# First full version of the embedding, selective-scan and FP6 feed-forward tower: raw five-engine pipeline over sixteen groups of four sequences

A Trainium2 kernel in raw Bass, reviewed for correctness before it was run.

## The reference

~~~python
import numpy as np
import jax
import jax.numpy as jnp
def _softmax(x, axis=-1):
    return jax.nn.softmax(x, axis=axis)
def _gelu(x):
    return jax.nn.gelu(x, approximate=True)
def _silu(x):
    return jax.nn.silu(x)
def _sigmoid(x):
    return jax.nn.sigmoid(x)
def _layernorm(x, axis=-1, eps=1e-05):
    m = jnp.mean(x, axis=axis, keepdims=True)
    v = jnp.var(x, axis=axis, keepdims=True)
    return (x - m) / jnp.sqrt(v + eps)
def _scatter_add(tgt, idx, src, axis=0):
    return tgt.at[idx].add(src)
def _segment_sum(src, seg, n):
    return jax.ops.segment_sum(src, seg, n)
kernel_name = 'mk_lm_tower_d1_tok_ids1024_r4_b8a3a0'
def setup_inputs(seed: int=0):
    np.random.seed(seed)
    _w = jnp.asarray
    def _rec_inputs():
        import jax
        import jax.numpy as jnp
        _rk = jax.random.key(seed)
        x = jax.random.randint(jax.random.fold_in(_rk, 1), (64, 128), 0, 31983, jnp.int32)
        return x
    x = _rec_inputs()
    def _L0_tok_setup():
        import jax, jax.numpy as jnp
        import numpy as np
        VOCAB = 8000
        FEATURES = 256
        key = jax.random.key(seed)
        k1, k2 = jax.random.split(key)
        input_ids = jax.random.randint(k1, (2, 512), 0, VOCAB, dtype=jnp.int32)
        embedding = jax.random.normal(k2, (VOCAB, FEATURES), dtype=jnp.float32) * 0.02
        return {'input_ids': input_ids, 'embedding': embedding}
    _L0_tok_all = _L0_tok_setup()
    _L0_tok_in = {k: v for k, v in _L0_tok_all.items() if k in ('embedding',)}
    del _L0_tok_all
    def _L0_attn_setup():
        import jax, jax.numpy as jnp
        import numpy as np
        D_MODEL = 256
        D_STATE = 16
        D_CONV = 4
        D_INNER = 2 * D_MODEL
        BATCH = 2
        SEQ = 256
        def _ssm_forward(x, W_in, conv_w, conv_b, W_xproj, W_dt, b_dt, A_log, D, W_out):
            Bsz, L, _ = x.shape
            xz = x @ W_in
            x_inner, z = jnp.split(xz, 2, axis=-1)
            xp = jnp.pad(x_inner, ((0, 0), (D_CONV - 1, 0), (0, 0)))
            x_conv = conv_b + sum((xp[:, k:k + L, :] * conv_w[:, k] for k in range(D_CONV)))
            x_conv = jax.nn.silu(x_conv)
            x_dbl = x_conv @ W_xproj
            delta, Bm, Cm = jnp.split(x_dbl, [D_INNER, D_INNER + D_STATE], axis=-1)
            delta = jax.nn.softplus(delta @ W_dt + b_dt)
            A = -jnp.exp(A_log)
            def step(state, inp):
                x_t, d_t, B_t, C_t = inp
                decay = jnp.exp(d_t[:, :, None] * A)
                state = decay * state + B_t[:, None, :] * x_t[:, :, None]
                y_t = jnp.sum(state * C_t[:, None, :], axis=-1) + x_t * D
                return (state, y_t)
            init = jnp.zeros((Bsz, D_INNER, D_STATE), x.dtype)
            xs = (jnp.swapaxes(x_conv, 0, 1), jnp.swapaxes(delta, 0, 1), jnp.swapaxes(Bm, 0, 1), jnp.swapaxes(Cm, 0, 1))
            _, ys = jax.lax.scan(step, init, xs)
            y = jnp.swapaxes(ys, 0, 1) * jax.nn.silu(z)
            return y @ W_out
        key = jax.random.key(seed)
        ks = jax.random.split(key, 8)
        s = 0.02
        f32 = jnp.float32
        return {'x': jax.random.normal(ks[0], (BATCH, SEQ, D_MODEL), f32), 'W_in': jax.random.normal(ks[1], (D_MODEL, 2 * D_INNER), f32) * s, 'conv_w': jax.random.normal(ks[2], (D_INNER, D_CONV), f32) * s, 'conv_b': jnp.zeros((D_INNER,), f32), 'W_xproj': jax.random.normal(ks[3], (D_INNER, D_INNER + 2 * D_STATE), f32) * s, 'W_dt': jax.random.normal(ks[4], (D_INNER, D_INNER), f32) * s, 'b_dt': jnp.zeros((D_INNER,), f32), 'A_log': jnp.log(jax.random.uniform(ks[5], (D_INNER, D_STATE), f32, 0.0001, 1.0)), 'D': jnp.ones((D_INNER,), f32), 'W_out': jax.random.normal(ks[6], (D_INNER, D_MODEL), f32) * s}
    _L0_attn_all = _L0_attn_setup()
    _L0_attn_in = {k: v for k, v in _L0_attn_all.items() if k in ('W_in', 'conv_w', 'conv_b', 'W_xproj', 'W_dt', 'b_dt', 'A_log', 'D', 'W_out')}
    del _L0_attn_all
    def _L0_ffn_setup():
        import jax, jax.numpy as jnp
        import numpy as np
        BLOCK_SIZE = 32
        FP6_E2M3_MAX = 7.5
        def _build_fp6_e2m3_grid():
            vals = set()
            for bits in range(64):
                s = bits >> 5 & 1
                e = bits >> 3 & 3
                m = bits & 7
                v = m / 8.0 if e == 0 else (1.0 + m / 8.0) * 2.0 ** (e - 1)
                vals.add(-v if s else v)
            return np.array(sorted(vals), dtype=np.float32)
        _GRID = jnp.asarray(_build_fp6_e2m3_grid())
        def _nearest_on_grid(x, grid):
            idx = jnp.clip(jnp.searchsorted(grid, x), 0, grid.shape[0] - 1)
            idx_lo = jnp.maximum(idx - 1, 0)
            v_hi = grid[idx]
            v_lo = grid[idx_lo]
            return jnp.where(jnp.abs(x - v_lo) <= jnp.abs(x - v_hi), v_lo, v_hi)
        def _mx_quantize(t, eps=1e-30):
            rows, K = t.shape
            blocks = t.reshape(rows, K // BLOCK_SIZE, BLOCK_SIZE)
            scales = jnp.maximum(jnp.max(jnp.abs(blocks), axis=-1) / FP6_E2M3_MAX, eps)
            q = _nearest_on_grid(blocks / scales[..., None], _GRID)
            return (q, scales)
        key = jax.random.key(seed)
        k1, k2, k3 = jax.random.split(key, 3)
        x = jax.random.normal(k1, (8, 2048, 256), dtype=jnp.float32)
        weight = jax.random.normal(k2, (256, 256), dtype=jnp.float32) * 0.02
        bias = jax.random.normal(k3, (256,), dtype=jnp.float32) * 0.02
        return {'x': x, 'weight': weight, 'bias': bias}
    _L0_ffn_all = _L0_ffn_setup()
    _L0_ffn_in = {k: v for k, v in _L0_ffn_all.items() if k in ('weight', 'bias')}
    del _L0_ffn_all
    return {'x': x, 'L0_tok_embedding': _L0_tok_in['embedding'], 'L0_attn_W_in': _L0_attn_in['W_in'], 'L0_attn_conv_w': _L0_attn_in['conv_w'], 'L0_attn_conv_b': _L0_attn_in['conv_b'], 'L0_attn_W_xproj': _L0_attn_in['W_xproj'], 'L0_attn_W_dt': _L0_attn_in['W_dt'], 'L0_attn_b_dt': _L0_attn_in['b_dt'], 'L0_attn_A_log': _L0_attn_in['A_log'], 'L0_attn_D': _L0_attn_in['D'], 'L0_attn_W_out': _L0_attn_in['W_out'], 'L0_ffn_weight': _L0_ffn_in['weight'], 'L0_ffn_bias': _L0_ffn_in['bias']}
def reference(x, L0_tok_embedding, L0_attn_W_in, L0_attn_conv_w, L0_attn_conv_b, L0_attn_W_xproj, L0_attn_W_dt, L0_attn_b_dt, L0_attn_A_log, L0_attn_D, L0_attn_W_out, L0_ffn_weight, L0_ffn_bias):
    import jax
    import jax.numpy as jnp
    def _L0_tok_ref(input_ids, embedding):
        import jax, jax.numpy as jnp
        import numpy as np
        VOCAB = 8000
        FEATURES = 256
        iota = jax.lax.iota(jnp.int32, VOCAB)
        one_hot = (input_ids[..., None] == iota).astype(embedding.dtype)
        return jnp.dot(one_hot, embedding)
    def _L0_attn_ref(x, W_in, conv_w, conv_b, W_xproj, W_dt, b_dt, A_log, D, W_out):
        import jax, jax.numpy as jnp
        import numpy as np
        D_MODEL = 256
        D_STATE = 16
        D_CONV = 4
        D_INNER = 2 * D_MODEL
        BATCH = 2
        SEQ = 256
        def _ssm_forward(x, W_in, conv_w, conv_b, W_xproj, W_dt, b_dt, A_log, D, W_out):
            Bsz, L, _ = x.shape
            xz = x @ W_in
            x_inner, z = jnp.split(xz, 2, axis=-1)
            xp = jnp.pad(x_inner, ((0, 0), (D_CONV - 1, 0), (0, 0)))
            x_conv = conv_b + sum((xp[:, k:k + L, :] * conv_w[:, k] for k in range(D_CONV)))
            x_conv = jax.nn.silu(x_conv)
            x_dbl = x_conv @ W_xproj
            delta, Bm, Cm = jnp.split(x_dbl, [D_INNER, D_INNER + D_STATE], axis=-1)
            delta = jax.nn.softplus(delta @ W_dt + b_dt)
            A = -jnp.exp(A_log)
            def step(state, inp):
                x_t, d_t, B_t, C_t = inp
                decay = jnp.exp(d_t[:, :, None] * A)
                state = decay * state + B_t[:, None, :] * x_t[:, :, None]
                y_t = jnp.sum(state * C_t[:, None, :], axis=-1) + x_t * D
                return (state, y_t)
            init = jnp.zeros((Bsz, D_INNER, D_STATE), x.dtype)
            xs = (jnp.swapaxes(x_conv, 0, 1), jnp.swapaxes(delta, 0, 1), jnp.swapaxes(Bm, 0, 1), jnp.swapaxes(Cm, 0, 1))
            _, ys = jax.lax.scan(step, init, xs)
            y = jnp.swapaxes(ys, 0, 1) * jax.nn.silu(z)
            return y @ W_out
        return _ssm_forward(x, W_in, conv_w, conv_b, W_xproj, W_dt, b_dt, A_log, D, W_out)
    def _L0_ffn_ref(x, weight, bias):
        import jax, jax.numpy as jnp
        import numpy as np
        BLOCK_SIZE = 32
        FP6_E2M3_MAX = 7.5
        def _build_fp6_e2m3_grid():
            vals = set()
            for bits in range(64):
                s = bits >> 5 & 1
                e = bits >> 3 & 3
                m = bits & 7
                v = m / 8.0 if e == 0 else (1.0 + m / 8.0) * 2.0 ** (e - 1)
                vals.add(-v if s else v)
            return np.array(sorted(vals), dtype=np.float32)
        _GRID = jnp.asarray(_build_fp6_e2m3_grid())
        def _nearest_on_grid(x, grid):
            idx = jnp.clip(jnp.searchsorted(grid, x), 0, grid.shape[0] - 1)
            idx_lo = jnp.maximum(idx - 1, 0)
            v_hi = grid[idx]
            v_lo = grid[idx_lo]
            return jnp.where(jnp.abs(x - v_lo) <= jnp.abs(x - v_hi), v_lo, v_hi)
        def _mx_quantize(t, eps=1e-30):
            rows, K = t.shape
            blocks = t.reshape(rows, K // BLOCK_SIZE, BLOCK_SIZE)
            scales = jnp.maximum(jnp.max(jnp.abs(blocks), axis=-1) / FP6_E2M3_MAX, eps)
            q = _nearest_on_grid(blocks / scales[..., None], _GRID)
            return (q, scales)
        batch_shape = x.shape[:-1]
        in_features = x.shape[-1]
        x2 = x.astype(jnp.float32).reshape(-1, in_features)
        w2 = weight.astype(jnp.float32)
        xq, xs = _mx_quantize(x2)
        wq, ws = _mx_quantize(w2)
        xd = (xq * xs[..., None]).reshape(x2.shape)
        wd = (wq * ws[..., None]).reshape(w2.shape)
        out = xd @ wd.T + bias
        return out.reshape(*batch_shape, -1)
    h = _L0_tok_ref(x, L0_tok_embedding)
    h = h + _L0_attn_ref(_layernorm(h, axis=-1), L0_attn_W_in, L0_attn_conv_w, L0_attn_conv_b, L0_attn_W_xproj, L0_attn_W_dt, L0_attn_b_dt, L0_attn_A_log, L0_attn_D, L0_attn_W_out)
    h = h + _L0_ffn_ref(_layernorm(h, axis=-1), L0_ffn_weight, L0_ffn_bias)
    return h
_drawn_inputs = setup_inputs
def setup_inputs(seed=0):
    import zlib
    import numpy as np
    out = dict(_drawn_inputs(seed))
    spreads = {'L0_attn_conv_b': (0.0, 0.1), 'L0_attn_b_dt': (0.0, 0.8), 'L0_attn_D': (1.0, 0.2)}
    factors = {'L0_attn_W_xproj': 4.555, 'L0_attn_W_dt': 8.0, 'L0_attn_A_log': 4.897}
    for name, (base, spread) in spreads.items():
        noise = np.random.default_rng([zlib.crc32(name.encode()), seed]).standard_normal(out[name].shape)
        drawn = base * np.exp(spread * noise) if base else spread * noise
        out[name] = jnp.asarray(drawn.astype(out[name].dtype))
    for name, factor in factors.items():
        out[name] = (out[name] * factor).astype(out[name].dtype)
    return out
~~~

## The kernel

A first version; none has passed the check yet.

The kernel computes the whole tower in one launch: an embedding gather that leaves out-of-vocabulary rows at zero, layer norm, the Mamba block, a second layer norm, and an FP6 block-quantized linear layer with both residuals. Four sequences of 128 tokens make a 512-column group. Within group g the sixteen state steps run while group g+1 is projected and group g-1 goes through output projection and FFN. Each scan covers all channel tiles and sequences in one instruction by holding the decay at zero at every sequence start. B and C are split into three bf16 parts and broadcast by selector matmuls, and `W_xproj`'s delta columns are folded with `W_dt` into one weight.

~~~python
import numpy as np
import concourse.bass as bass
from concourse import mybir
from contextlib import ExitStack
def mamba_fp6_tower(nc, ids, emb, w_in, conv_w, conv_b, w_bc3, w_xd_t, w_dt, b_dt, a_log, d_skip,
                    w_out, w_ffn, bias_ffn, spill, out):
    fp32 = mybir.dt.float32
    bf16 = mybir.dt.bfloat16
    i32 = mybir.dt.int32
    ALU = mybir.AluOpType
    ACT = mybir.ActivationFunctionType
    AX = mybir.AxisListType
    P = 128
    BATCH, L = out.shape[0], out.shape[1]
    DM = out.shape[2]
    VOCAB = emb.shape[0]
    KT = DM // P
    DT = w_in.shape[2] // (2 * P)
    DI = DT * P
    NS = a_log.shape[2]
    TAPS = conv_w.shape[2]
    NB = 4
    T = NB * L
    G = BATCH // NB
    BLK = 32
    NBLK = DM // BLK
    FP6_MAX = 7.5
    TINY = 1e-30
    LN_EPS = 1e-5
    PARTS = 3
    BC = 2 * NS
    ROUND = 1.5 * 2.0 ** 20
    EXPONENT = 0x7F800000
    DEC_RING, BX_RING, CH_RING, CB_RING = 2, 4, 2, 2
    LAG = 3
    ctx = ExitStack()
    with ctx:
        def sb(name, shape, dt=fp32):
            return ctx.enter_context(nc.sbuf_tensor(name, shape, dt))
        def pb(name, shape, dt=fp32):
            return ctx.enter_context(nc.psum_tensor(name, shape, dt))
        def sem(name):
            return ctx.enter_context(nc.semaphore(name))
        ids_sb = sb("ids_sb", [P, BATCH], i32)
        ids_now = sb("ids_now", [P, NB], i32)
        w_in_sb = sb("w_in_sb", [P, KT, 2 * DI])
        w_eff = sb("w_eff", [P, DT, DI])
        w_bc_sb = sb("w_bc_sb", [P, DT, PARTS * BC])
        w_out_sb = sb("w_out_sb", [P, DT, DM])
        w_ffn_t = sb("w_ffn_t", [P, KT, DM])
        conv_w_sb = sb("conv_w_sb", [P, DT, TAPS])
        conv_b_sb = sb("conv_b_sb", [P, DT])
        b_dt_sb = sb("b_dt_sb", [P, DT])
        a_neg = sb("a_neg", [P, DT, NS])
        d_sb = sb("d_sb", [P, DT])
        bias_sb = sb("bias_sb", [P, DM])
        ident = sb("ident", [P, P])
        pick = sb("pick", [PARTS * BC, BC, P], bf16)
        neg_half = sb("neg_half", [P, NB])
        ln_eps = sb("ln_eps", [P, NB])
        zero = sb("zero", [P, 1])
        held = sb("held", [P, 2])
        e = sb("e", [P, NB, DM])
        x_hat = sb("x_hat", [P, NB, DM])
        x_t = sb("x_t", [P, KT, T])
        cv = sb("cv", [P, DT, T])
        xc = sb("xc", [P, 2, DT, T])
        sz = sb("sz", [P, 2, DT, T])
        delta = sb("delta", [P, 2, DT, T])
        bc_parts = sb("bc_parts", [PARTS * BC, 2, T], bf16)
        bc_rest = sb("bc_rest", [PARTS * BC, T])
        dec = sb("dec", [P, DEC_RING, DT, T])
        bx = sb("bx", [P, BX_RING, DT, T])
        ch = sb("ch", [P, CH_RING, DT, T])
        cb = sb("cb", [P, CB_RING, T])
        yg = sb("yg", [P, DT, T])
        h = sb("h", [P, NB, DM])
        x2 = sb("x2", [P, NB, DM])
        v = sb("v", [P, NB, DM])
        c = sb("c", [P, NB, DM])
        xd_t = sb("xd_t", [P, KT, T])
        st1 = sb("st1", [P, NB, 6])
        mv1 = sb("mv1", [P, NB, 2])
        ve1 = sb("ve1", [P, NB])
        rs1 = sb("rs1", [P, NB])
        st2 = sb("st2", [P, NB, 6])
        mv2 = sb("mv2", [P, NB, 2])
        ve2 = sb("ve2", [P, NB])
        rs2 = sb("rs2", [P, NB])
        amax = sb("amax", [P, NB * NBLK])
        scale = sb("scale", [P, NB * NBLK])
        inv = sb("inv", [P, NB * NBLK])
        y_ps = pb("y_ps", [P, DT, T])
        b_ps = pb("b_ps", [P, T])
        c_ps = pb("c_ps", [P, T])
        pj = [pb(f"pj{k}", [P, T]) for k in range(2)]
        w_xd_t_sb = bx[:, 0, :, :]
        w_dt_sb = bx[:, 1, :, :]
        wf = bx[:, 2, 0, 0:KT * DM].rearrange("p (a k) -> p a k", a=KT)
        wv = bx[:, 2, 1, 0:KT * DM].rearrange("p (a k) -> p a k", a=KT)
        wc = bx[:, 2, 2, 0:KT * DM].rearrange("p (a k) -> p a k", a=KT)
        loaded = sem("loaded")
        filled = sem("filled")
        consts_ready = sem("consts_ready")
        w_eff_ready = sem("w_eff_ready")
        w_eff_copied = sem("w_eff_copied")
        a_exp = sem("a_exp")
        wq = sem("wq")
        w_ffn_turned = sem("w_ffn_turned")
        w_ffn_copied = sem("w_ffn_copied")
        e_cleared = sem("e_cleared")
        e_gathered = sem("e_gathered")
        spilled = sem("spilled")
        h_loaded = sem("h_loaded")
        out_stored = sem("out_stored")
        ln1_stats = sem("ln1_stats")
        ln1_mean = sem("ln1_mean")
        ln1_var = sem("ln1_var")
        ln1_rstd = sem("ln1_rstd")
        ln1_done = sem("ln1_done")
        xt_ready = sem("xt_ready")
        xt_copied = sem("xt_copied")
        xi_ready = sem("xi_ready")
        tap_done = sem("tap_done")
        conv_step = sem("conv_step")
        conv_done = sem("conv_done")
        xc_ready = sem("xc_ready")
        z_ready = sem("z_ready")
        sz_ready = sem("sz_ready")
        bc_ready = sem("bc_ready")
        part1 = sem("part1")
        rest1 = sem("rest1")
        part2 = sem("part2")
        rest2 = sem("rest2")
        part3 = sem("part3")
        parts_ready = sem("parts_ready")
        u_ready = sem("u_ready")
        u_used = sem("u_used")
        sp_exp = sem("sp_exp")
        sp_ln = sem("sp_ln")
        delta_ready = sem("delta_ready")
        b_bcast = sem("b_bcast")
        c_bcast = sem("c_bcast")
        c_copied = sem("c_copied")
        decay_ready = sem("decay_ready")
        bx_done = sem("bx_done")
        scanned = sem("scanned")
        weighted = sem("weighted")
        y_summed = sem("y_summed")
        y_read = sem("y_read")
        gated = sem("gated")
        o_ready = sem("o_ready")
        o_added = sem("o_added")
        ln2_stats = sem("ln2_stats")
        ln2_mean = sem("ln2_mean")
        ln2_var = sem("ln2_var")
        ln2_rstd = sem("ln2_rstd")
        ln2_done = sem("ln2_done")
        h_biased = sem("h_biased")
        q_amax = sem("q_amax")
        q_scale = sem("q_scale")
        q_inv = sem("q_inv")
        q_scaled = sem("q_scaled")
        q_exp = sem("q_exp")
        q_step = sem("q_step")
        q_up = sem("q_up")
        q_grid = sem("q_grid")
        xd_ready = sem("xd_ready")
        t2_ready = sem("t2_ready")
        t2_copied = sem("t2_copied")
        f_ready = sem("f_ready")
        f_added = sem("f_added")
        ALL_LOADED = 16 * 13
        block = ctx.enter_context(nc.Block())
        def seq(ap):
            return ap.rearrange("p (b t) -> p b t", b=NB)
        def over_dt(ap):
            return ap.unsqueeze(1).broadcast_to([P, DT, T])
        def over_blk(ap, n):
            return ap.unsqueeze(2).broadcast_to([P, n, BLK])
        def blocks(ap):
            return ap.rearrange("p a (k s) -> p (a k) s", s=BLK)
        def groups(eng, body):
            body(0, 0, False, True)
            with eng.Fori(0, (G - 2) // 2) as i:
                body(2 * i + 1, 1, True, True)
                body(2 * i + 2, 0, True, True)
            body(G - 1, (G - 1) % 2, True, False)
        @block.sync
        def _(sp):
            for dst, src in ((ids_sb[:, :], ids), (w_in_sb[:, :, :], w_in), (conv_w_sb[:, :, :], conv_w),
                             (conv_b_sb[:, :], conv_b), (w_xd_t_sb, w_xd_t), (w_dt_sb, w_dt),
                             (w_bc_sb[:, :, :], w_bc3), (b_dt_sb[:, :], b_dt), (a_neg[:, :, :], a_log),
                             (d_sb[:, :], d_skip), (w_out_sb[:, :, :], w_out), (wf, w_ffn),
                             (bias_sb[:, :], bias_ffn.partition_broadcast(P))):
                sp.dma_start(dst, src).then_inc(loaded, 16)
            def spill_rows(g):
                sp.wait_ge(e_gathered, 16 * NB * (g + 1))
                sp.dma_start(spill[g, :, :], e[:, :, :].rearrange("p b m -> p (b m)")).then_inc(spilled, 16)
            def load_residual(g, first):
                sp.wait_ge(spilled, 16 * (g + 1))
                if not first:
                    sp.wait_ge(out_stored, 16 * g)
                sp.dma_start(h[:, :, :].rearrange("p b m -> p (b m)"), spill[g, :, :]).then_inc(h_loaded, 16)
            def store_out(g):
                sp.wait_ge(f_added, 2 * (g + 1))
                sp.dma_start(out.rearrange("(g b) t m -> g t b m", b=NB)[g], h[:, :, :]).then_inc(out_stored, 16)
            spill_rows(0)
            spill_rows(1)
            load_residual(0, True)
            spill_rows(2)
            store_out(0)
            with sp.Fori(0, G - 3) as i:
                load_residual(i + 1, False)
                spill_rows(i + 3)
                store_out(i + 1)
            load_residual(G - 2, False)
            store_out(G - 2)
            load_residual(G - 1, False)
            store_out(G - 1)
            sp.wait_ge(out_stored, 16 * G)
        @block.gpsimd
        def _(pool):
            pool.memset(ident[:, :], 0.0).then_inc(filled, 1)
            pool.memset(pick[:, :, :], 0.0).then_inc(filled, 1)
            pool.memset(dec[:, :, :, :].rearrange("p r d (b t) -> p (r d b) t", b=NB)[:, :, 0:1], 0.0)\
                .then_inc(consts_ready, 1)
            pool.memset(neg_half[:, :], -0.5).then_inc(consts_ready, 1)
            pool.memset(ln_eps[:, :], LN_EPS).then_inc(consts_ready, 1)
            pool.memset(zero[:, :], 0.0).then_inc(consts_ready, 1)
            pool.wait_ge(filled, 2)
            pool.affine_select(out=ident[:, :], in_=ident[:, :], compare_op=ALU.not_equal, fill=1.0, base=0,
                               pattern=[[-1, P]], channel_multiplier=1).then_inc(consts_ready, 1)
            for r in range(PARTS):
                if r:
                    pool.wait_ge(filled, 2 + r)
                pool.affine_select(out=pick[:, :, :], in_=pick[:, :, :], compare_op=ALU.not_equal, fill=1.0,
                                   base=-BC * r, pattern=[[-1, BC], [0, P]], channel_multiplier=1)\
                    .then_inc(filled, 1)
            pool.wait_ge(loaded, ALL_LOADED)
            pool.wait_ge(consts_ready, 5)
            def gather(g, first):
                if not first:
                    pool.wait_ge(ln1_done, NB * g)
                    pool.wait_ge(spilled, 16 * g)
                none = zero[:, 0:1].broadcast_to([P, NB * DM]).rearrange("p (b m) -> p b m", b=NB)
                pool.tensor_tensor(e[:, :, :], none, none, ALU.add).then_inc(e_cleared, 1)
                pool.tensor_copy(ids_now[:, :], ids_sb[:, bass.ds(g * NB, NB)]).then_inc(e_cleared, 1)
                pool.wait_ge(e_cleared, 2 * (g + 1))
                pool.tensor_tensor(held[:, 1:2], zero[:, 0:1], zero[:, 0:1], ALU.add)
                for j in range(NB):
                    pool.indirect_dma_start(
                        out=e[:, j, :], out_offset=None, in_=emb,
                        in_offset=bass.IndirectOffsetOnAxis(ap=ids_now[:, j:j + 1], axis=0),
                        bounds_check=VOCAB - 1, oob_is_err=False).then_inc(e_gathered, 16)
            def ln1(g):
                pool.wait_ge(ln1_mean, NB * (g + 1))
                if not (isinstance(g, int) and g == 0):
                    pool.wait_ge(ln1_done, NB * g)
                pool.tensor_tensor(ve1[:, :], mv1[:, :, 1], ln_eps[:, :], ALU.add).then_inc(ln1_var, 1)
                pool.wait_ge(ln1_var, g + 1)
                pool.tensor_tensor(rs1[:, :], ve1[:, :], neg_half[:, :], ALU.pow).then_inc(ln1_rstd, 1)
            def ln2(g):
                pool.wait_ge(ln2_mean, NB * (g + 1))
                if not (isinstance(g, int) and g == 0):
                    pool.wait_ge(ln2_done, NB * g)
                pool.tensor_tensor(ve2[:, :], mv2[:, :, 1], ln_eps[:, :], ALU.add).then_inc(ln2_var, 1)
                pool.wait_ge(ln2_var, g + 1)
                pool.tensor_tensor(rs2[:, :], ve2[:, :], neg_half[:, :], ALU.pow).then_inc(ln2_rstd, 1)
            def softplus_sum(g, q):
                pool.wait_ge(sp_ln, g + 1)
                pool.wait_ge(u_used, DT * (g + 1))
                pool.tensor_tensor(delta[:, q, :, :], delta[:, q, :, :], cv[:, :, :], ALU.add)\
                    .then_inc(delta_ready, 1)
            def weight(g, n):
                s = NS * g + n
                pool.wait_ge(scanned, s + 1)
                pool.wait_ge(c_copied, s + 1)
                if not isinstance(s, int) or s >= CH_RING:
                    pool.wait_ge(y_summed, s + 1 - CH_RING)
                pool.tensor_tensor(ch[:, n % CH_RING, :, :], bx[:, n % BX_RING, :, :],
                                   over_dt(cb[:, n % CB_RING, :]), ALU.mult).then_inc(weighted, 1)
            def gate(g, q):
                pool.wait_ge(y_read, DT * (g + 1))
                pool.wait_ge(sz_ready, DT * (g + 1))
                pool.tensor_tensor(yg[:, :, :], yg[:, :, :], sz[:, q, :, :], ALU.mult).then_inc(gated, 1)
            def bias_residual(g):
                pool.wait_ge(ln2_done, NB * (g + 1))
                pool.tensor_tensor(h[:, :, :], h[:, :, :], bias_sb[:, :].unsqueeze(1).broadcast_to([P, NB, DM]),
                                   ALU.add).then_inc(h_biased, 1)
            def to_block_units(g):
                pool.wait_ge(q_inv, g + 1)
                pool.tensor_tensor(blocks(v[:, :, :]), blocks(x2[:, :, :]), over_blk(inv[:, :], NB * NBLK),
                                   ALU.mult).then_inc(q_scaled, 1)
            def from_block_units(g):
                pool.wait_ge(q_grid, g + 1)
                pool.tensor_tensor(blocks(x2[:, :, :]), blocks(v[:, :, :]), over_blk(scale[:, :], NB * NBLK),
                                   ALU.mult).then_inc(xd_ready, 1)
            gather(0, True)
            ln1(0)
            gather(1, False)
            softplus_sum(0, 0)
            def group(g, par, ffn, proj):
                for n in range(NS):
                    weight(g, n)
                    if proj and n == 0:
                        ln1(g + 1)
                    if ffn and n == 2:
                        gate(g - 1, 1 - par)
                    if proj and n == 4 and not (isinstance(g, int) and g + 2 >= G):
                        gather(g + 2, False)
                    if ffn and n == 5:
                        ln2(g - 1)
                    if ffn and n == 7:
                        bias_residual(g - 1)
                        to_block_units(g - 1)
                    if ffn and n == 9:
                        from_block_units(g - 1)
                    if proj and n == NS - 2:
                        softplus_sum(g + 1, 1 - par)
            group(0, 0, False, True)
            with pool.Fori(0, (G - 4) // 2) as i:
                group(2 * i + 1, 1, True, True)
                group(2 * i + 2, 0, True, True)
            group(G - 3, 1, True, True)
            group(G - 2, 0, True, True)
            group(G - 1, 1, True, False)
            gate(G - 1, 1)
            ln2(G - 1)
            bias_residual(G - 1)
            to_block_units(G - 1)
            from_block_units(G - 1)
        @block.scalar
        def _(act):
            act.wait_ge(loaded, ALL_LOADED)
            act.activation(a_neg[:, :, :], a_neg[:, :, :], ACT.Exp).then_inc(a_exp, 1)
            act.wait_ge(a_exp, 1)
            act.mul(a_neg[:, :, :], a_neg[:, :, :], -1.0).then_inc(a_exp, 1)
            for k in range(DT):
                act.wait_ge(w_eff_ready, k + 1)
                act.copy(w_eff[:, k, :], y_ps[:, k, :]).then_inc(w_eff_copied, 1)
            act.wait_ge(w_ffn_turned, 1)
            act.copy(w_ffn_t[:, :, :], pj[0][:, 0:KT * DM].rearrange("p (a o) -> p a o", a=KT))\
                .then_inc(w_ffn_copied, 1)
            def copy_xt(g, k):
                act.wait_ge(xt_ready, KT * g + k + 1)
                if not (isinstance(g, int) and g == 0):
                    act.wait_ge(z_ready, DT * g)
                act.copy(x_t[:, k, :], pj[k][:, :]).then_inc(xt_copied, 1)
            def last_tap(g, d, first):
                act.wait_ge(xi_ready, DT * g + d + 1)
                if not first:
                    act.wait_ge(delta_ready, g)
                act.activation(cv[:, d, :], pj[d % 2][:, :], ACT.Identity, bias=conv_b_sb[:, d:d + 1],
                               scale=conv_w_sb[:, d, TAPS - 1:TAPS]).then_inc(tap_done, 1)
            def silu_z(g, d, q, old):
                act.wait_ge(z_ready, DT * g + d + 1)
                if old:
                    act.wait_ge(gated, g - 1)
                act.activation(sz[:, q, d, :], pj[d % 2][:, :], ACT.Silu).then_inc(sz_ready, 1)
            def silu_x(g, q, old):
                act.wait_ge(conv_done, DT * (g + 1))
                if old:
                    act.wait_ge(y_read, DT * (g - 1))
                act.activation(xc[:, q, :, :], cv[:, :, :], ACT.Silu).then_inc(xc_ready, 1)
            def first_part(g, q, old):
                act.wait_ge(bc_ready, g + 1)
                if old:
                    act.wait_ge(c_bcast, NS * (g - 1))
                act.copy(bc_parts[:, q, :], pj[0][0:PARTS * BC, :]).then_inc(part1, 1)
            def softplus_u(g, d, q, old):
                act.wait_ge(u_ready, DT * g + d + 1)
                if old:
                    act.wait_ge(decay_ready, NS * (g - 1))
                if d == 0:
                    act.wait_ge(xc_ready, g + 1)
                act.activation(delta[:, q, d, :], pj[(d + 1) % 2][:, :], ACT.Relu, bias=b_dt_sb[:, d:d + 1])
                act.activation(cv[:, d, :], pj[(d + 1) % 2][:, :], ACT.Abs, bias=b_dt_sb[:, d:d + 1])\
                    .then_inc(u_used, 1)
            def softplus_ln(g):
                act.wait_ge(u_used, DT * (g + 1))
                act.activation(cv[:, :, :], cv[:, :, :], ACT.Exp, scale=-1.0).then_inc(sp_exp, 1)
                act.wait_ge(sp_exp, g + 1)
                act.activation(cv[:, :, :], cv[:, :, :], ACT.Ln, bias=1.0).then_inc(sp_ln, 1)
            def copy_c(g, n):
                s = NS * g + n
                act.wait_ge(c_bcast, s + 1)
                if not isinstance(s, int) or s >= CB_RING:
                    act.wait_ge(weighted, s + 1 - CB_RING)
                act.copy(cb[:, n % CB_RING, :], c_ps[:, :]).then_inc(c_copied, 1)
            def decays(g, n, q):
                s = NS * g + n
                if n == 0:
                    act.wait_ge(delta_ready, g + 1)
                if not isinstance(s, int) or s >= DEC_RING:
                    act.wait_ge(scanned, s + 1 - DEC_RING)
                for d in range(DT):
                    last = act.activation(seq(dec[:, n % DEC_RING, d, :])[:, :, 1:L],
                                          seq(delta[:, q, d, :])[:, :, 1:L], ACT.Exp,
                                          scale=a_neg[:, d, n:n + 1])
                last.then_inc(decay_ready, 1)
            def copy_t2(g, k):
                act.wait_ge(t2_ready, KT * g + k + 1)
                act.copy(xd_t[:, k, :], pj[(k + 1) % 2][:, :]).then_inc(t2_copied, 1)
            for k in range(KT):
                copy_xt(0, k)
            for d in range(DT):
                last_tap(0, d, True)
            for d in range(DT):
                silu_z(0, d, 0, False)
            silu_x(0, 0, False)
            first_part(0, 0, False)
            for d in range(DT):
                softplus_u(0, d, 0, False)
            softplus_ln(0)
            act.wait_ge(consts_ready, 5)
            act.wait_ge(a_exp, 2)
            def group(g, par, ffn, proj):
                q, old = 1 - par, ffn
                for n in range(NS):
                    copy_c(g, n)
                    decays(g, n, par)
                    if proj and n == 2:
                        for k in range(KT):
                            copy_xt(g + 1, k)
                    if proj and n in (3, 6):
                        last_tap(g + 1, 0 if n == 3 else 2, False)
                        last_tap(g + 1, 1 if n == 3 else 3, False)
                    if proj and n == 8:
                        for d in range(DT):
                            silu_z(g + 1, d, q, old)
                        silu_x(g + 1, q, old)
                    if proj and n == 9:
                        first_part(g + 1, q, old)
                    if proj and n in (10, 11, 12, 13):
                        softplus_u(g + 1, n - 10, q, old)
                    if proj and n == 13:
                        softplus_ln(g + 1)
                    if ffn and n == 14:
                        for k in range(KT):
                            copy_t2(g - 1, k)
            groups(act, group)
            for k in range(KT):
                copy_t2(G - 1, k)
        @block.tensor
        def _(pe):
            pe.wait_ge(loaded, ALL_LOADED)
            pe.wait_ge(consts_ready, 5)
            for k in range(DT):
                for j in range(DT):
                    last = pe.matmul(y_ps[:, k, :], w_xd_t_sb[:, j, k * P:(k + 1) * P], w_dt_sb[:, j, :],
                                     start=(j == 0), stop=(j == DT - 1))
                last.then_inc(w_eff_ready, 1)
            pe.wait_ge(wq, 8)
            for a in range(KT):
                for k in range(KT):
                    last = pe.transpose(pj[0][:, k * DM + a * P:k * DM + (a + 1) * P],
                                        wf[:, a, k * P:(k + 1) * P], ident[:, :])
            last.then_inc(w_ffn_turned, 1)
            pe.wait_ge(w_ffn_copied, 1)
            pe.wait_ge(w_eff_copied, DT)
            pe.wait_ge(filled, 2 + PARTS)
            def turn_x(g, k, ffn):
                if k == 0:
                    pe.wait_ge(ln1_done, NB * (g + 1))
                if not (isinstance(g, int) and g == 0):
                    pe.wait_ge(u_used, DT * g)
                if ffn:
                    pe.wait_ge(f_added, 2 * g - 4)
                for j in range(NB):
                    last = pe.transpose(pj[k][:, j * P:(j + 1) * P], x_hat[:, j, k * P:(k + 1) * P], ident[:, :])
                last.then_inc(xt_ready, 1)
            def project_x(g, d, ffn):
                if d < 2:
                    pe.wait_ge(xt_copied, KT * (g + 1))
                else:
                    pe.wait_ge(conv_done, DT * g + d - 1)
                    if ffn:
                        pe.wait_ge(o_added, 2 * (g - 2) + d - 1)
                for k in range(KT):
                    last = pe.matmul(pj[d % 2][:, :], w_in_sb[:, k, d * P:(d + 1) * P], x_t[:, k, :],
                                     start=(k == 0), stop=(k == KT - 1))
                last.then_inc(xi_ready, 1)
            def project_z(g, d):
                if d < 2:
                    pe.wait_ge(conv_done, DT * g + d + 3)
                else:
                    pe.wait_ge(sz_ready, DT * g + d - 1)
                for k in range(KT):
                    last = pe.matmul(pj[d % 2][:, :], w_in_sb[:, k, DI + d * P:DI + (d + 1) * P], x_t[:, k, :],
                                     start=(k == 0), stop=(k == KT - 1))
                last.then_inc(z_ready, 1)
            def project_bc(g):
                pe.wait_ge(sz_ready, DT * g + 3)
                pe.wait_ge(xc_ready, g + 1)
                for k in range(DT):
                    last = pe.matmul(pj[0][0:PARTS * BC, :], w_bc_sb[:, k, :], xc[:, g_par(g), k, :],
                                     start=(k == 0), stop=(k == DT - 1))
                last.then_inc(bc_ready, 1)
            parity = [0]
            def g_par(g):
                return parity[0]
            def project_u(g, d):
                if d == 0:
                    pe.wait_ge(sz_ready, DT * (g + 1))
                elif d == 1:
                    pe.wait_ge(part1, g + 1)
                    pe.wait_ge(rest1, g + 1)
                else:
                    pe.wait_ge(u_used, DT * g + d - 1)
                for k in range(DT):
                    last = pe.matmul(pj[(d + 1) % 2][:, :], w_eff[:, k, d * P:(d + 1) * P],
                                     xc[:, g_par(g), k, :], start=(k == 0), stop=(k == DT - 1))
                last.then_inc(u_ready, 1)
            def broadcast(g, n, q):
                s = NS * g + n
                if n == 0:
                    pe.wait_ge(parts_ready, g + 1)
                if not (isinstance(s, int) and s == 0):
                    pe.wait_ge(bx_done, s)
                pe.matmul(b_ps[:, :], pick[:, n, :], bc_parts[:, q, :], start=True, stop=True)\
                    .then_inc(b_bcast, 1)
                if not (isinstance(s, int) and s == 0):
                    pe.wait_ge(c_copied, s)
                pe.matmul(c_ps[:, :], pick[:, NS + n, :], bc_parts[:, q, :], start=True, stop=True)\
                    .then_inc(c_bcast, 1)
            def sum_state(g, n):
                pe.wait_ge(weighted, NS * g + n + 1)
                if n == 0 and not (isinstance(g, int) and g == 0):
                    pe.wait_ge(y_read, DT * g)
                for d in range(DT):
                    last = pe.matmul(y_ps[:, d, :], ident[:, :], ch[:, n % CH_RING, d, :],
                                     start=(n == 0), stop=(n == NS - 1))
                last.then_inc(y_summed, 1)
            def project_out(g, k, last_group):
                if k == 0:
                    pe.wait_ge(gated, g + 1)
                if last_group:
                    pe.wait_ge(f_added, 2 * g)
                else:
                    pe.wait_ge(conv_done, DT * (g + 2) + k + 1)
                for j in range(2):
                    for d in range(DT):
                        t0 = (2 * k + j) * P
                        last = pe.matmul(pj[k][:, j * DM:(j + 1) * DM], yg[:, d, t0:t0 + P], w_out_sb[:, d, :],
                                         start=(d == 0), stop=(d == DT - 1))
                last.then_inc(o_ready, 1)
            def turn_xd(g, k, proj):
                if k == 0:
                    pe.wait_ge(xd_ready, g + 1)
                if proj:
                    pe.wait_ge(u_used, DT * (g + 2) + 3 + k)
                else:
                    pe.wait_ge(o_added, 2 * (g + 1))
                for j in range(NB):
                    last = pe.transpose(pj[(k + 1) % 2][:, j * P:(j + 1) * P], x2[:, j, k * P:(k + 1) * P],
                                        ident[:, :])
                last.then_inc(t2_ready, 1)
            def project_ffn(g, k):
                pe.wait_ge(t2_copied, KT * (g + 1))
                for j in range(2):
                    for a in range(KT):
                        t0 = (2 * k + j) * P
                        last = pe.matmul(pj[(k + 1) % 2][:, j * DM:(j + 1) * DM], xd_t[:, a, t0:t0 + P],
                                         w_ffn_t[:, a, :], start=(a == 0), stop=(a == KT - 1))
                last.then_inc(f_ready, 1)
            parity[0] = 0
            for k in range(KT):
                turn_x(0, k, False)
            for d in range(DT):
                project_x(0, d, False)
            for d in range(DT):
                project_z(0, d)
            project_bc(0)
            for d in range(DT):
                project_u(0, d)
            def group(g, par, ffn, proj):
                for n in range(NS):
                    broadcast(g, n, par)
                    if n >= LAG:
                        sum_state(g, n - LAG)
                    elif ffn:
                        sum_state(g - 1, NS - LAG + n)
                    parity[0] = 1 - par
                    if proj and n == 2:
                        for k in range(KT):
                            turn_x(g + 1, k, ffn)
                    if proj and n == 3:
                        project_x(g + 1, 0, ffn)
                        project_x(g + 1, 1, ffn)
                    if ffn and n in (4, 5):
                        project_out(g - 1, n - 4, not proj)
                    if proj and n == 6:
                        project_x(g + 1, 2, ffn)
                        project_x(g + 1, 3, ffn)
                    if proj and n == 7:
                        project_z(g + 1, 0)
                        project_z(g + 1, 1)
                    if proj and n == 8:
                        project_z(g + 1, 2)
                        project_z(g + 1, 3)
                    if proj and n == 9:
                        project_bc(g + 1)
                    if proj and n in (10, 11, 12, 13):
                        project_u(g + 1, n - 10)
                    if ffn and n == 14:
                        for k in range(KT):
                            turn_xd(g - 1, k, proj)
                    if ffn and n == 15:
                        for k in range(2):
                            project_ffn(g - 1, k)
            groups(pe, group)
            for n in range(NS - LAG, NS):
                sum_state(G - 1, n)
            for k in range(2):
                project_out(G - 1, k, True)
            for k in range(KT):
                turn_xd(G - 1, k, False)
            for k in range(2):
                project_ffn(G - 1, k)
        @block.vector
        def _(dve):
            dve.wait_ge(loaded, ALL_LOADED)
            dve.wait_ge(consts_ready, 5)
            NW = KT * NBLK
            dve.tensor_reduce(amax[:, 0:NW], blocks(wf), AX.X, ALU.max, apply_absolute_value=True).then_inc(wq, 1)
            dve.wait_ge(wq, 1)
            dve.tensor_scalar(scale[:, 0:NW], amax[:, 0:NW], 1.0 / FP6_MAX, TINY, ALU.mult, ALU.max).then_inc(wq, 1)
            dve.wait_ge(wq, 2)
            dve.reciprocal(inv[:, 0:NW], scale[:, 0:NW]).then_inc(wq, 1)
            dve.wait_ge(wq, 3)
            dve.tensor_tensor(blocks(wv), blocks(wf), over_blk(inv[:, 0:NW], NW), ALU.mult).then_inc(wq, 1)
            dve.wait_ge(wq, 4)
            dve.tensor_scalar(wc.bitcast(i32), wv.bitcast(i32), EXPONENT, None, ALU.bitwise_and).then_inc(wq, 1)
            dve.wait_ge(wq, 5)
            dve.tensor_scalar(wc, wc, 1.0, ROUND, ALU.max, ALU.mult).then_inc(wq, 1)
            dve.wait_ge(wq, 6)
            dve.tensor_tensor(wv, wv, wc, ALU.add).then_inc(q_up, 1)
            dve.wait_ge(q_up, 1)
            dve.tensor_tensor(wv, wv, wc, ALU.subtract).then_inc(wq, 1)
            dve.wait_ge(wq, 7)
            dve.tensor_tensor(blocks(wf), blocks(wv), over_blk(scale[:, 0:NW], NW), ALU.mult).then_inc(wq, 1)
            dve.wait_ge(wq, 8)
            def ln_stats(g, src, st, mv, stats, mean, arrived, count):
                dve.wait_ge(arrived, count)
                for j in range(NB):
                    dve.bn_stats(st[:, j, :], src[:, j, :]).then_inc(stats, 1)
                dve.wait_ge(stats, NB * (g + 1))
                dve.tensor_copy(held[:, 0:1], zero[:, 0:1])
                for j in range(NB):
                    dve.bn_aggr(mv[:, j, :], st[:, j, :]).then_inc(mean, 1)
            def ln_apply(dst, src, mv, rs, done):
                for j in range(NB):
                    dve.tensor_scalar(dst[:, j, :], src[:, j, :], mv[:, j, 0:1], rs[:, j:j + 1],
                                      ALU.subtract, ALU.mult).then_inc(done, 1)
            def ln1_a(g):
                ln_stats(g, e, st1, mv1, ln1_stats, ln1_mean, e_gathered, 16 * NB * (g + 1))
            def ln1_b(g, first):
                dve.wait_ge(ln1_rstd, g + 1)
                if not first:
                    dve.wait_ge(xt_ready, KT * g)
                ln_apply(x_hat, e, mv1, rs1, ln1_done)
            def convolve(g, d):
                dve.wait_ge(tap_done, DT * g + d + 1)
                for back in range(1, TAPS):
                    if back > 1:
                        dve.wait_ge(conv_step, 2 * (DT * g + d) + back - 1)
                    acc = seq(cv[:, d, :])[:, :, back:L]
                    dve.scalar_tensor_tensor(out=acc, in0=seq(pj[d % 2][:, :])[:, :, 0:L - back],
                                             scalar=conv_w_sb[:, d, TAPS - 1 - back:TAPS - back], in1=acc,
                                             op0=ALU.mult, op1=ALU.add)\
                        .then_inc(conv_step if back < TAPS - 1 else conv_done, 1)
            def split_bc(g, q):
                dve.wait_ge(part1, g + 1)
                if not (isinstance(g, int) and g == 0):
                    dve.wait_ge(part3, g)
                dve.tensor_tensor(bc_rest[:, :], pj[0][0:PARTS * BC, :], bc_parts[:, q, :], ALU.subtract)\
                    .then_inc(rest1, 1)
                dve.wait_ge(rest1, g + 1)
                dve.tensor_copy(bc_parts[BC:2 * BC, q, :], bc_rest[BC:2 * BC, :]).then_inc(part2, 1)
                dve.tensor_copy(bc_parts[2 * BC:3 * BC, q, :], bc_rest[2 * BC:3 * BC, :]).then_inc(part2, 1)
                dve.wait_ge(part2, 2 * (g + 1))
                dve.tensor_tensor(bc_rest[2 * BC:3 * BC, :], bc_rest[2 * BC:3 * BC, :],
                                  bc_parts[2 * BC:3 * BC, q, :], ALU.subtract).then_inc(rest2, 1)
                dve.wait_ge(rest2, g + 1)
                dve.tensor_copy(bc_parts[2 * BC:3 * BC, q, :], bc_rest[2 * BC:3 * BC, :]).then_inc(part3, 1)
                dve.wait_ge(part3, g + 1)
                dve.sem_inc(parts_ready, 1)
            def times_b(g, n, q):
                s = NS * g + n
                if n == 0:
                    dve.wait_ge(xc_ready, g + 1)
                dve.wait_ge(b_bcast, s + 1)
                if not isinstance(s, int) or s >= BX_RING:
                    dve.wait_ge(weighted, s + 1 - BX_RING)
                dve.tensor_tensor(bx[:, n % BX_RING, :, :], xc[:, q, :, :], over_dt(b_ps[:, :]), ALU.mult)\
                    .then_inc(bx_done, 1)
            def scan(g, n):
                s = NS * g + n
                dve.wait_ge(decay_ready, s + 1)
                dve.wait_ge(bx_done, s + 1)
                flat = bx[:, n % BX_RING, :, :].rearrange("p d t -> p (d t)")
                dve.tensor_tensor_scan(flat, dec[:, n % DEC_RING, :, :].rearrange("p d t -> p (d t)"), flat,
                                       0.0, ALU.mult, ALU.add).then_inc(scanned, 1)
            def read_y(g, q):
                dve.wait_ge(y_summed, NS * (g + 1))
                if not (isinstance(g, int) and g == 0):
                    dve.wait_ge(o_ready, 2 * g)
                for d in range(DT):
                    dve.scalar_tensor_tensor(out=yg[:, d, :], in0=xc[:, q, d, :], scalar=d_sb[:, d:d + 1],
                                             in1=y_ps[:, d, :], op0=ALU.mult, op1=ALU.add).then_inc(y_read, 1)
            def add_out(g, k):
                dve.wait_ge(o_ready, 2 * g + k + 1)
                dve.wait_ge(h_loaded, 16 * (g + 1))
                part = h[:, 2 * k:2 * k + 2, :]
                dve.tensor_tensor(part, pj[k][:, :].rearrange("p (j m) -> p j m", j=2), part, ALU.add)\
                    .then_inc(o_added, 1)
            def ln2_b(g):
                dve.wait_ge(ln2_rstd, g + 1)
                if not (isinstance(g, int) and g == 0):
                    dve.wait_ge(t2_ready, KT * g)
                ln_apply(x2, h, mv2, rs2, ln2_done)
            def block_scales(g):
                dve.wait_ge(ln2_done, NB * (g + 1))
                dve.tensor_reduce(amax[:, :], blocks(x2[:, :, :]), AX.X, ALU.max, apply_absolute_value=True)\
                    .then_inc(q_amax, 1)
                dve.wait_ge(q_amax, g + 1)
                dve.tensor_scalar(scale[:, :], amax[:, :], 1.0 / FP6_MAX, TINY, ALU.mult, ALU.max)\
                    .then_inc(q_scale, 1)
                dve.wait_ge(q_scale, g + 1)
                dve.reciprocal(inv[:, :], scale[:, :]).then_inc(q_inv, 1)
            def to_grid(g):
                dve.wait_ge(q_scaled, g + 1)
                dve.tensor_scalar(c[:, :, :].bitcast(i32), v[:, :, :].bitcast(i32), EXPONENT, None,
                                  ALU.bitwise_and).then_inc(q_exp, 1)
                dve.wait_ge(q_exp, g + 1)
                dve.tensor_scalar(c[:, :, :], c[:, :, :], 1.0, ROUND, ALU.max, ALU.mult).then_inc(q_step, 1)
                dve.wait_ge(q_step, g + 1)
                dve.tensor_tensor(v[:, :, :], v[:, :, :], c[:, :, :], ALU.add).then_inc(q_up, 1)
                dve.wait_ge(q_up, g + 2)
                dve.tensor_tensor(v[:, :, :], v[:, :, :], c[:, :, :], ALU.subtract).then_inc(q_grid, 1)
            def add_ffn(g, k):
                dve.wait_ge(f_ready, 2 * g + k + 1)
                dve.wait_ge(h_biased, g + 1)
                part = h[:, 2 * k:2 * k + 2, :]
                dve.tensor_tensor(part, pj[(k + 1) % 2][:, :].rearrange("p (j m) -> p j m", j=2), part, ALU.add)\
                    .then_inc(f_added, 1)
            ln1_a(0)
            ln1_b(0, True)
            for d in range(DT):
                convolve(0, d)
            split_bc(0, 0)
            dve.wait_ge(w_eff_ready, DT)
            dve.wait_ge(w_ffn_turned, 1)
            def group(g, par, ffn, proj):
                for n in range(NS):
                    times_b(g, n, par)
                    if n:
                        scan(g, n - 1)
                    if proj and n == 0:
                        ln1_a(g + 1)
                    if proj and n == 1:
                        ln1_b(g + 1, False)
                    if ffn and n == 2:
                        read_y(g - 1, 1 - par)
                    if proj and n in (3, 4, 6, 7):
                        convolve(g + 1, n - 3 if n < 5 else n - 4)
                    if ffn and n in (4, 5):
                        add_out(g - 1, n - 4)
                    if ffn and n == 5:
                        ln_stats(g - 1, h, st2, mv2, ln2_stats, ln2_mean, o_added, 2 * g)
                    if ffn and n == 6:
                        ln2_b(g - 1)
                        block_scales(g - 1)
                    if ffn and n == 8:
                        to_grid(g - 1)
                    if proj and n == 9:
                        split_bc(g + 1, 1 - par)
                    if ffn and n == 15:
                        for k in range(2):
                            add_ffn(g - 1, k)
                scan(g, NS - 1)
            groups(dve, group)
            read_y(G - 1, 1)
            for k in range(2):
                add_out(G - 1, k)
            ln_stats(G - 1, h, st2, mv2, ln2_stats, ln2_mean, o_added, 2 * G)
            ln2_b(G - 1)
            block_scales(G - 1)
            to_grid(G - 1)
            for k in range(2):
                add_ffn(G - 1, k)
def kernel(**inputs):
    import concourse.bacc as bacc
    from concourse.bass_utils import run_bass_kernel_spmd
    P, PARTS = 128, 3
    a = {k: np.asarray(v) for k, v in inputs.items()}
    di, n_proj = a["L0_attn_W_xproj"].shape
    dm = a["L0_attn_W_out"].shape[1]
    batch, length = a["x"].shape
    dt = di // P
    def rows(w):
        return np.ascontiguousarray(w.reshape(-1, P, w.shape[-1]).transpose(1, 0, 2))
    def cols(w):
        return np.ascontiguousarray(w.reshape(-1, P).T)
    wx = a["L0_attn_W_xproj"]
    arrays = {
        "ids": np.ascontiguousarray(a["x"].T),
        "emb": a["L0_tok_embedding"],
        "w_in": rows(a["L0_attn_W_in"]),
        "conv_w": rows(a["L0_attn_conv_w"]),
        "conv_b": cols(a["L0_attn_conv_b"]),
        "w_bc3": rows(np.concatenate([wx[:, di:]] * PARTS, axis=1)),
        "w_xd_t": rows(np.ascontiguousarray(wx[:, :di].T)),
        "w_dt": rows(a["L0_attn_W_dt"]),
        "b_dt": cols(a["L0_attn_b_dt"]),
        "a_log": rows(a["L0_attn_A_log"]),
        "d_skip": cols(a["L0_attn_D"]),
        "w_out": rows(a["L0_attn_W_out"]),
        "w_ffn": rows(a["L0_ffn_weight"]),
        "bias_ffn": a["L0_ffn_bias"],
    }
    nc = bacc.Bacc("TRN2", target_bir_lowering=False, num_devices=1)
    aps = [nc.dram_tensor(f"in_{k}", w.shape, mybir.dt.from_np(w.dtype), kind="ExternalInput").ap()
           for k, w in arrays.items()]
    spill = nc.dram_tensor("spill", (batch // 4, P, 4 * dm), mybir.dt.float32, kind="Internal").ap()
    out = nc.dram_tensor("out", (batch, length, dm), mybir.dt.float32, kind="ExternalOutput").ap()
    mamba_fp6_tower(nc, *aps, spill, out)
    r = run_bass_kernel_spmd(nc, [{f"in_{k}": w for k, w in arrays.items()}], core_ids=[0])
    return r.results[0]["out"]
~~~

## The check

The check is the build for the chip, then a run in the instruction-level simulator with its race detector on. The run must end, and the outputs must be finite and agree with the reference within bounds. The ways it can end:

A. it passes
B. a data race: two accesses to the same memory (SBUF, PSUM or DRAM) that nothing orders, a PSUM bank conflict among them
C. a semaphore race: a wait that different increments can meet, or an increment or clear that is not ordered with a wait and can change what the wait sees
D. deadlock or hang: instructions wait on each other for ever, whether the build finds the cycle, the simulator stops, or the run times out
E. NaN or inf turns up in an output or on the way
F. wrong values: finite, but they differ from the reference by more than the check allows
G. a read of memory that was never written or still holds another tile's data, or an access out of bounds
H. the build refuses the kernel: no space, an operand or instruction that the hardware rules do not allow, or a check of the builder such as low-precision accumulation
I. the chip stops the program with an error

## The review, before the run

Sizes: G=16, T=512, DT=4, KT=2, NS=16. SBUF sums to about 207,200 bytes per partition. The Trainium skill's SBUF page leaves about 208 KiB (212,992 bytes), so it fits narrowly. PSUM is 4+1+1+2 = 8 banks exactly. There are 71 semaphores.

**The two `pj` banks** carry the most risk, with eight kinds of tenant per group.
- `turn_x(g+1)` waits `u_used >= DT*(g+1)` and `f_added >= 2*(g+1)-4 = 2(g-1)`. That covers the last u reads and `add_ffn(g-2)`.
- `project_x` d<2 waits for both `xt_copied`. For d=2,3 it waits for convolve 0,1 and `o_added` 2(g-1)+1,+2.
- `project_out` k waits `conv_done >= DT*(g+1)+k+1`. In the last group it waits `f_added >= 28` instead, and 30 in the tail.
- `project_z` waits for convolve 2,3, then for silu 0,1. `project_bc` waits for silu 2.
- u0 waits for silu 3, u1 for `part1` and `rest1`, and u2,u3 for u0,u1.
- `turn_xd` k=0 takes `pj[1]` after u2, and k=1 takes `pj[0]` after u3.
- Every tenant is read before replacement, and no two engines meet in one bank.

**Rings.**
- `bx` (4): `weighted >= s-3`. `ch` (2): `y_summed >= s-1`. `cb` (2): `weighted >= s-1`. `dec` (2): `scanned >= s-1`. All are exact, and 16 is a multiple of each ring.
- The weights staged in `bx` are protected by DVE's `wait_ge(w_eff_ready, DT)` and `wait_ge(w_ffn_turned, 1)`.

**Parity buffers.** `xc` waits `y_read >= DT*(gg-1)`, `sz` waits `gated >= gg-1`, `delta` waits `decay_ready >= NS*(gg-1)`, and `bc_parts` waits `c_bcast >= NS*(gg-1)`. Each covers group gg-2. `cv` is protected by `delta_ready >= gg`.

**`y_ps`.** `sum_state(g,0)` waits `y_read >= DT*g`. The last three sums of g-1 run at n=0..2 and `read_y` follows at n=2. Each bank holds one open accumulation group. `project_out` puts two groups in one bank, but the first is complete before the second's start flag clears the written bits.

**DMA.** The four gathers share `e_gathered` but are awaited as a full 64 per group. `gather(g)` waits for `spilled` and `ln1_done`, so one spill is in flight. Loads and stores of `h` alternate through `out_stored`.

**Deadlock.** Walking n=0..15:
- `ln2_b` at DVE n=6 needs Pool n=5, which needs `scan(5)` (issued earlier in DVE n=6) and PE's `sum_state(3)`.
- `to_grid` at n=8 needs Pool n=7, whose `scan(7)` precedes it.
- `add_ffn` at n=15 needs ACT n=14, PE n=15 and earlier Pool trips (`bias_residual` at n=7, `from_block_units` at n=9).
- SP's `spill(g+1)` follows `store_out(g-2)`, finished in group g-1, before `gather(g+2)` needs it.
- No cycle was found. The Pool split (0, 1–12, 13, 14, 15) matches 0, 1–14, 15 elsewhere, and SP covers 0..15.

**Same-engine dependencies.** The `conv_step`, `rest1/part2/rest2/part3`, `q_exp/q_step/q_up`, `sp_exp` and `ln1_var` waits cover their own dependent pairs. `q_up >= g+2` allows for the weight pass.

**Uninitialised reads.** Column 0 of each 128-step run in `dec` is memset and the rest is written. Skipped gather rows were zeroed first. `pick` and `ident` are filled fully.

**Layouts.** The folded weight, the conv tap index `TAPS-1-back`, the transposed FFN weight and the output rearrange all agree with the reference.

**Numerics.** ROUND = 1.5·2^20 gives step 1/8 below 2, and the exponent mask scales it to 1/4 and 1/2, which is the E2M3 grid. Ties go to even instead of down, but exact ties are rare. Rounding noise flips perhaps a hundred of two million values by one step, about 1e-3 against outputs near 0.3. The stable softplus and fp32 scans are safe.

**Hardware rules.** Pool never touches PSUM. Each DVE instruction has at most one PSUM input. SBUF operand pairs start in the same quadrant.

**Least trust:** builder acceptance of many register-valued waits inside large `Fori` bodies, Pool `ALU.pow`, the immediate `bias=1.0` on `Ln`, and `Silu` in the simulator. Next come FP6 flips against tight bounds.

A 0.65, B 0.06, C 0.03, D 0.05, E 0.02, F 0.07, G 0.02, H 0.09, I 0.01.

Forecast: A

## The result

The version passed the check.

## Why

No earlier try and no run with a part left out is shown. The pass shows that the version as a whole satisfies this check, and the points below are read from the code. Every altered form is not run.

**The two `pj` banks.** One close handover is at trips 4 to 6 of group g.
- `project_out(g-1, 1)` takes `pj[1]` after `pe.wait_ge(conv_done, DT * (g + 2) + k + 1)`. With that function's own g equal to g-1, this is convolve 1 of group g+1. The broadcast wait at PE trip 5 reaches only `times_b` of trip 4, which DVE issues before that convolve.
- `project_x(g+1, 3)` takes `pj[1]` next, after `pe.wait_ge(o_added, 2 * (g - 2) + d - 1)`. At PE trip 6 the broadcast reaches only `times_b` of trip 5, which DVE issues before `add_out(g-1, 1)`.
- Dropping that wait would let the projection overwrite sums not yet added (not run).

**State rings and `LAG`.** `weight` at step s waits for the sum of s-2. PE issues that sum at step s+1, after `broadcast` of s+1. That broadcast's C half needs `copy_c` of s, whose ring wait is on `weight` of s-2, so this chain goes back in time.

With `LAG = 5` the chain would close at group 0 (not run). In code order, Pool's `weight(0, 2)` waits for `sum_state(0, 0)`. PE would place that sum in trip 5, behind `broadcast(0, 5)`. The broadcast waits for `copy_c(0, 4)`, and that waits for `weighted >= 3`, which is `weight(0, 2)` itself.

**One scan over sixteen runs.** `consts_ready` reaches 5 only after the memset of column 0 of every 128-step run in `dec`. `decays` writes only `[:, :, 1:L]`, so the zeros survive all ring reuse. Writing from column 0 would carry state from one sequence or channel tile into the next and give wrong values (not run).

**Split B and C.** `dve.sem_inc(parts_ready, 1)` is a bare increment, not attached to the copy that produces the data. It is sound because `dve.wait_ge(part3, g + 1)` stands before it, and the third part itself depends on `part2` and `rest2`. Without that wait PE could read a part not yet written (not run).

**Gather.** `gather(g)` waits for `ln1_done` and `spilled`. The spill itself waits for all 64 counts of `e_gathered`, so `e` and `ids_now` are free. Pool peels groups 13 to 15 so that the integer test `g + 2 >= G` works. With the common `groups` split, group 14 would hold a register and call `gather(16)`, asking for columns 64 to 67 of a 64-column `ids_sb` (not run).

**FP6.** Masking the exponent, clamping at 1 and multiplying by 1.5·2^20 makes add-then-subtract round to 1/8, 1/4 or 1/2, as E2M3 needs. `q_up >= g + 2` counts the weight pass as well.

**Not settled.** The pass does not show how far the error lay from the bound or how many FP6 values landed one step away. It does not show which waits are needed and which repeat an order held elsewhere, nor whether the extra writes to `held` matter.

## On a chip

The pass leaves open whether ScalarE's Exp, Ln and Silu are accurate enough on silicon; the Trainium skill's ScalarE page gives exp a 400 ULP budget, and a small shift before the FP6 step can move a value to the next grid point. Nothing shown tells how Pool's `ALU.pow` or the dropped out-of-range gather rows behave on a chip, or how long the kernel takes.

## The review in hindsight

The forecast was right. The step that carried most of it was listing the tenants of the two `pj` banks in order and matching each except `project_ffn` with a wait, including the last-group forms `f_added >= 28` and 30. The wait left out for `project_ffn` is `t2_copied >= KT * (g + 1)`, which covers both copies of the `turn_xd` results. The walk of trips 0 to 15 then found no cycle, and the differing Pool split was checked against the other engines.

Three other places were passed over, though none hid a fault. The rings were called exact from their own waits, without weighing `LAG` against `CH_RING` and `CB_RING`, where a lag of 5 would close a cycle (not run). The bare `dve.sem_inc(parts_ready, 1)` was not examined. The reuse of `x2`, `scale` and `inv` across groups was not named; `dve.wait_ge(t2_ready, KT * g)` in `ln2_b` orders it, since `turn_xd` waits for `xd_ready`.

The figure of perhaps a hundred flipped FP6 values was an estimate without a derivation, and the pass does not confirm the number. The doubts about the builder, `ALU.pow`, `bias=1.0` and `Silu` could not be closed from the code; the pass closes them for the build and the simulator only.

## What to carry to other kernels

When several stages share a PSUM bank, list the tenants in program order and find, for each handover, the wait or waits that cover every reader; check the first and last groups apart, since their waits differ. In a pipeline with a lag, follow the chain of ring waits through every engine and see that it always ends at an earlier step. A standalone semaphore increment does not by itself show that earlier engine work has finished, as the Trainium skill's PSUM page explains for increments on sequencer instructions; check that a wait that covers the producer's completion, or an explicit drain, stands before it, or that it sits on a drain.
